# A change to a kernel

A Trainium2 kernel in raw Bass. Each change is traced through the code before it is run; then its result is given, and at the end why.

## The inputs

From the reference program:

~~~python
kernel_name = 'mk_seq_postln_d1_jaxref_r8_f4a712'
_drawn_inputs = setup_inputs
def setup_inputs(seed: int=0):
    np.random.seed(seed)
    _w = jnp.asarray
    def _L0_attn_setup():
        import jax, jax.numpy as jnp
        import numpy as np
        B, T, DM = (2, 256, 128)
        DH = 128
        NH = DM // DH
        ROTARY_BASE = 10000.0
        def fractional_rope(x, base):
            dh = x.shape[-1]
            rot, skip = jnp.split(x, 2, axis=-1)
            width = rot.shape[-1]
            half = width // 2
            t = rot.shape[-2]
            positions = jnp.arange(t)[:, None]
            dims = jnp.arange(half)
            ang_freqs = jnp.power(base, -dims / half)[None, :]
            radians = positions * ang_freqs
            cos = jnp.cos(radians).astype(x.dtype)
            sin = jnp.sin(radians).astype(x.dtype)
            even, odd = jnp.split(rot, 2, axis=-1)
            r_even = even * cos - odd * sin
            r_odd = even * sin + odd * cos
            return jnp.concatenate([r_even, r_odd, skip], axis=-1)
        key = jax.random.key(seed)
        ks = jax.random.split(key, 5)
        scale = (1.0 / DM) ** 0.5
        x = jax.random.normal(ks[0], (B, T, DM), dtype=jnp.float32)
        wq = jax.random.normal(ks[1], (NH, DM, DH), dtype=jnp.float32) * scale
        wk = jax.random.normal(ks[2], (NH, DM, DH), dtype=jnp.float32) * scale
        wv = jax.random.normal(ks[3], (NH, DM, DH), dtype=jnp.float32) * scale
        wo = jax.random.normal(ks[4], (NH * DH, DM), dtype=jnp.float32) * (1.0 / (NH * DH)) ** 0.5
        return {'x': x, 'wq': wq, 'wk': wk, 'wv': wv, 'wo': wo}
    _L0_attn_in = _L0_attn_setup()
    def _L0_ffn_setup():
        import jax, jax.numpy as jnp
        import numpy as np
        def _binarize(w):
            alpha = jax.lax.stop_gradient(jnp.mean(jnp.abs(w), axis=1, keepdims=True))
            bw = alpha * jnp.sign(w)
            return w + jax.lax.stop_gradient(bw - w)
        key = jax.random.key(seed)
        k1, k2, k3, k4, k5 = jax.random.split(key, 5)
        D, H = (128, 512)
        x = jax.random.normal(k1, (64, 196, D), dtype=jnp.float32)
        w1 = jax.random.normal(k2, (H, D), dtype=jnp.float32) * 0.02
        b1 = jax.random.normal(k3, (H,), dtype=jnp.float32) * 0.02
        w2 = jax.random.normal(k4, (D, H), dtype=jnp.float32) * 0.02
        b2 = jax.random.normal(k5, (D,), dtype=jnp.float32) * 0.02
        return {'x': x, 'w1': w1, 'b1': b1, 'w2': w2, 'b2': b2}
    _L0_ffn_in = _L0_ffn_setup()
    _d = {'L0_attn_x': _L0_attn_in['x'], 'L0_attn_wq': _L0_attn_in['wq'], 'L0_attn_wk': _L0_attn_in['wk'], 'L0_attn_wv': _L0_attn_in['wv'], 'L0_attn_wo': _L0_attn_in['wo'], 'L0_ffn_w1': _L0_ffn_in['w1'], 'L0_ffn_b1': _L0_ffn_in['b1'], 'L0_ffn_w2': _L0_ffn_in['w2'], 'L0_ffn_b2': _L0_ffn_in['b2']}
    _x0 = _d['L0_attn_x']
    _d['L0_attn_x'] = jax.random.normal(jax.random.fold_in(jax.random.key(seed), 1), (8, 1024, 128), dtype=_x0.dtype)
    del _x0
    return _d
def setup_inputs(seed=0):
    import zlib
    import numpy as np
    out = dict(_drawn_inputs(seed))
    spreads = {}
    factors = {'L0_attn_wq': 6.157, 'L0_attn_wk': 6.087, 'L0_ffn_b1': 8.0, 'L0_ffn_b2': 2.786}
    for name, (base, spread) in spreads.items():
        noise = np.random.default_rng([zlib.crc32(name.encode()), seed]).standard_normal(out[name].shape)
        drawn = base * np.exp(spread * noise) if base else spread * noise
        out[name] = jnp.asarray(drawn.astype(out[name].dtype))
    for name, factor in factors.items():
        out[name] = (out[name] * factor).astype(out[name].dtype)
    return out
~~~

## The kernel

This version passes the check below. Parts that the changes do not touch are left out, as marked.

~~~python
import numpy as np
import concourse.bass as bass
from concourse import mybir
from contextlib import ExitStack
F32 = mybir.dt.float32
F32R = mybir.dt.float32r
BF16 = mybir.dt.bfloat16
ALU = mybir.AluOpType
ACT = mybir.ActivationFunctionType
AX = mybir.AxisListType
LN_EPS = 1e-5
MASKED = -1e30
def attention_ffn_kernel(nc, x, wq, wk, wv, wo, w1, b1, w2, b2, cos_t, sin_t, out):
    B, T, D = x.shape
    H = w1.shape[0]
    P = 128
    NT = T // P
    NF = H // P
    BANK = 512
    TG = BANK // P
    NG = NT // TG
    ROT = D // 2
    BLK = 32
    NB = P // BLK
    QK = 2 * D
    GROUPS = (range(0, 4), range(4, NT))
    SPOT = {r: (g, rows[-1] - r) for g, rows in enumerate(GROUPS) for r in rows}
    SQUARES = [TG * rows[-1] + 1 for rows in GROUPS]
    GROUP_IN = 16 * NB * NB
    LN_STEPS = 8
    LN2_STEPS = 9
    LAST = B - 1
    LATE = GROUPS[1]
    SHARED = (LAST - 2, LAST - 1)
    BY_PE = {rc: n + 1 for n, rc in enumerate((r, c) for c in (0, LAST) for r in LATE)}
    ctx = ExitStack()
    with ctx:
        def sb(name, shape, dt=F32):
            return ctx.enter_context(nc.sbuf_tensor(name, shape, dt))
        def sem(name):
            return ctx.enter_context(nc.semaphore(name))
        ident = sb("ident", [P, P])
# ... lines 43 to 45 left out
        sin_sb = sb("sin_sb", [P, NT, ROT])
# ... lines 47 to 57 left out
        xT = sb("xT", [P, T])
        xT_hi = sb("xT_hi", [P, T], F32R)
        xT_lo = sb("xT_lo", [P, T], F32R)
# ... lines 61 to 65 left out
        xa = [sb(f"xa{i}", [P, NT, D]) for i in range(2)]
# ... lines 67 to 93 left out
        pairs = [ctx.enter_context(nc.psum_tensor(f"pair{i}", [P, 2 * BANK], F32)) for i in range(3)]
        banks = [ctx.enter_context(nc.psum_tensor(f"bank{i}", [P, BANK], F32)) for i in range(2)]
        pair_of, bank_of = {}, {}
        s_wvo_in, s_wq_in, s_wk_in, s_table_in, s_ffn_in = (
            sem(n) for n in ("s_wvo_in", "s_wq_in", "s_wk_in", "s_table_in", "s_ffn_in"))
        s_bias_in = sem("s_bias_in")
        s_xq_in = sem("s_xq_in")
        s_x0_in = [sem(f"s_x0_in{h}") for h in range(NG)]
        s_xa_in, s_stored = ([sem(f"{n}{i}") for i in range(2)] for n in ("s_xa_in", "s_stored"))
# ... lines 103 to 107 left out
        def sems(name, n):
            return [sem(f"{name}{i}") for i in range(n)]
        s_qk, s_qkT, s_score, s_px, s_attn = (
            sems("s_qk", NG), sems("s_qkT", 4), sems("s_score", NT), sems("s_px", NT), sems("s_attn", NG))
        s_x1T, s_up, s_down, s_yTok = sems("s_x1T", NG), sems("s_up", NF), sems("s_down", NG), sems("s_yTok", NG)
        s_xT_hi, s_tok, s_qkT_hi, s_exp, s_pxT = (
            sems("s_xT_hi", NG), sems("s_tok", NG), sems("s_qkT_hi", 4), sems("s_exp", NT), sems("s_pxT", NG))
        s_x1T_hi, s_gelu, s_hid_hi, s_yT = sems("s_x1T_hi", NG), sems("s_gelu", NF), sems("s_hid_hi", NF), sems("s_yT", NG)
        s_xT, s_rot_mul, s_qkT_lo, s_max, s_turned = (
            sems("s_xT", NG), sems("s_rot_mul", NG), sems("s_qkT_lo", 4), sems("s_max", NT), sems("s_turned", NT))
        s_rinv, s_res1, s_stat1, s_x1, s_x1T_lo = (
            sems("s_rinv", NG), sems("s_res1", NT), sems("s_stat1", NG), sems("s_x1", NG), sems("s_x1T_lo", NG))
# ... lines 120 to 124 left out
        s_xT_lo, s_rot_add, s_hid_lo, s_ln1, s_ln2 = (
            sems("s_xT_lo", NG), sems("s_rot_add", NG), sems("s_hid_lo", NF), sems("s_ln1", NG), sem("s_ln2"))
        def half(h):
            return slice(h * BANK, (h + 1) * BANK)
        def tiles(h):
            return range(TG * h, TG * (h + 1))
        def by_squares(r, c):
            return sum((r, i) not in BY_PE for i in range(c + 1))
        def carried(g, c):
            return (16 * NB if g == 0 else GROUP_IN) * by_squares(GROUPS[g][-1], c)
        def squares(r, first, last):
            return slice(SPOT[r][1] + TG * first, SPOT[r][1] + TG * last + 1, TG)
        def columns(r):
            first = BANK - (r + 1) * P // 2 if r == TG else 0
            return first, first + (r + 1) * P
        def live(c):
            return 0 <= c < B
        def tokens_of(c):
            return x[c].rearrange("(n p) d -> p n d", p=P)
        low_dram = nc.dram_tensor("low_squares", (P, NB, SQUARES[0], BLK), F32, kind="Internal").ap()
        block = ctx.enter_context(nc.Block())
        @block.sync
        def _(sp):
            def stripe(c, n):
                return (xq[n * BLK:(n + 1) * BLK, :].rearrange("j (m i) -> j m i", i=BLK),
                        x[c].rearrange("(m j) d -> j m d", j=BLK)[:, :, n * BLK:(n + 1) * BLK])
            sp.dma_start(xa[0][:, 0:TG, :], tokens_of(0)[:, 0:TG, :]).then_inc(s_x0_in[0], 16)
            sp.dma_start(w_raw[:, D:2 * D], wk[0]).then_inc(s_wk_in, 16)
            for n in range(NB):
                sp.dma_start(*stripe(1, n)).then_inc(s_xq_in, 16)
            sp.dma_start(wv_sb, wv[0]).then_inc(s_wvo_in, 16)
            sp.dma_start(wo_sb, wo).then_inc(s_wvo_in, 16)
            sp.dma_start(w1_sb, w1.rearrange("(p f) d -> p f d", f=NF)).then_inc(s_ffn_in, 16)
            sp.dma_start(w2_sb, w2).then_inc(s_ffn_in, 16)
            sp.dma_start(b1_sb[:, :], b1.rearrange("(p f) -> p f", f=NF)).then_inc(s_bias_in, 16)
            sp.dma_start(b2_sb[:, :], b2.rearrange("(p a) -> p a", a=1)).then_inc(s_bias_in, 16)
            def stripes(c):
                for h in range(NG):
                    sp.wait_ge(s_xT[h], c)
                for n in range(NB):
                    sp.dma_start(*stripe(c, n)).then_inc(s_xq_in, 16)
            def tokens(c):
                if c > 1:
                    sp.wait_ge(s_res1[NT - 1], c - 1)
                sp.dma_start(xa[c % 2][:, :, :], tokens_of(c)).then_inc(s_xa_in[c % 2], 16)
            def carry(g, c):
                if by_squares(GROUPS[g][-1], c) == 1:
                    sp.wait_ge(s_const, 5 + 4)
                sp.wait_ge(s_turned[GROUPS[g][-1]], by_squares(GROUPS[g][-1], c))
                if c > 0:
                    sp.wait_ge(s_px[GROUPS[g][-1]], c)
                for n in range(NB):
                    for k in range(NB):
                        sp.dma_start(probT[g][k * BLK:(k + 1) * BLK, n, :, :],
                                     turned[g][n * BLK:(n + 1) * BLK, k, :, :]).then_inc(s_probT_in[g], 16)
            def low_out(c):
                if c == 0:
                    sp.wait_ge(s_const, 5 + 4)
                else:
                    sp.wait_ge(s_probT_in[0], carried(0, c - 1))
                sp.wait_ge(s_turned[GROUPS[0][-1]], c + 1)
                sp.dma_start(low_dram, turned[0][:, :, :, :]).then_inc(s_low_out, 16)
            def low_in(c):
                sp.wait_ge(s_low_out, 16 * (c + 1))
                if c > 0:
                    sp.wait_ge(s_px[GROUPS[0][-1]], c)
                blocks = low_dram.rearrange("(n j) k m i -> k j n (m i)", j=BLK)
                for k in range(NB):
                    sp.dma_start(probT[0][k * BLK:(k + 1) * BLK, :, :, :].rearrange("j n m i -> j n (m i)"), blocks[k]
                                 ).then_inc(s_probT_in[0], 16)
            def store(c):
                sp.wait_ge(s_y, c + 1)
                if c in SHARED:
                    sp.wait_ge(s_y_pool, 1 + SHARED.index(c))
                sp.dma_start(out[c].rearrange("(n p) d -> p n d", p=P), res2[c % 2][:, :, :]).then_inc(s_stored[c % 2], 16)
            def store_half(h, c):
                sp.wait_ge(s_y_act, h + 1)
                sp.wait_ge(s_y_dve, h + 1)
                ts = slice(TG * h, TG * (h + 1))
                sp.dma_start(out[c].rearrange("(n p) d -> p n d", p=P)[:, ts, :], res2[c % 2][:, ts, :]
                             ).then_inc(s_stored[c % 2], 16)
            stripes(2)
            low_out(0)
            low_in(0)
            stripes(3)
            tokens(1)
            stripes(B - 4)
            low_out(1)
            low_in(1)
            carry(1, 1)
            tokens(2)
            stripes(B - 3)
            low_out(2)
            low_in(2)
            carry(1, 2)
            stripes(B - 2)
            tokens(3)
            low_out(3)
            low_in(3)
# ... lines 224 to 252 left out
        def _(pool):
            pool.memset(ident[:, :], 0.0).then_inc(s_const, 1)
            pool.wait_ge(s_const, 1)
            pool.affine_select(out=ident[:, :], in_=ident[:, :], compare_op=ALU.not_equal, fill=1.0,
# ... lines 257 to 267 left out
                def after(n):
                    pool.wait_ge(done, before + n)
# ... lines 270 to 277 left out
                pool.tensor_scalar(part, m2, 1.0 / D, LN_EPS, ALU.mult, ALU.add).then_inc(done, 1)
                after(4)
                pool.tensor_tensor(square, semi, semi, ALU.mult).then_inc(done, 1)
                after(6)
                pool.tensor_tensor(part, part, square, ALU.add).then_inc(done, 1)
                after(7)
                pool.tensor_tensor(rstd, part, minus_half[:, ts], ALU.pow).then_inc(done, 1)
            def xT_low(h, c):
                pool.wait_ge(s_xT_hi[h], c + 1)
                if c > 0:
                    pool.wait_ge(s_qk[h], c)
                pool.tensor_tensor(xT_lo[:, half(h)], xT[:, half(h)], xT_hi[:, half(h)].bitcast(F32),
                                   ALU.subtract).then_inc(s_xT_lo[h], 1)
            def rotation_sum(h, c):
                pool.wait_ge(s_rot_mul[h], c + 1)
                if c > 0:
                    pool.wait_ge(s_qkT[2 * h + 1], c)
                four = tok[:, TG * h:TG * (h + 1), :].rearrange("p n (j d) -> p n j d", d=D)
                pool.tensor_tensor(four[:, :, :, 0:ROT], rot_cos[:, h, :, :, :], rot_sin[:, h, :, :, :],
                                   ALU.add).then_inc(s_rot_add[h], 1)
            def first_factors(h, c):
                pool.wait_ge(s_stat1[h], c + 1)
                norm_factors(stat1, ln1, slice(TG * h, TG * (h + 1)), s_ln1[h], LN_STEPS * c, 1.0)
            def second_factors(c):
                pool.wait_ge(s_stat2[0], c + 1)
                pool.wait_ge(s_stat2[1], c + 1)
                if c > 0:
                    pool.wait_ge(s_y, c)
                norm_factors(stat2, ln2, slice(0, NT), s_ln2, LN2_STEPS * c, -1.0)
                pool.wait_ge(s_ln2, LN2_STEPS * c + LN_STEPS)
                pool.tensor_tensor(ln2[:, 6, :], ln2[:, 2, :], ln2[:, 7, :], ALU.mult).then_inc(s_ln2, 1)
            def first_rstd(h, c):
                ts = slice(TG * h, TG * (h + 1))
                pool.wait_ge(s_ln1[h], LN_STEPS * c + 3)
                pool.tensor_tensor(ln1[:, 7, ts], ln1[:, 5, ts], minus_half[:, ts], ALU.pow).then_inc(s_ln1[h], 1)
            def second_rstd(h, c):
                ts = slice(TG * h, TG * (h + 1))
                pool.wait_ge(s_ln2_end[h], 3)
                pool.tensor_tensor(ln2[:, 7, ts], ln2[:, 5, ts], minus_half[:, ts], ALU.pow).then_inc(s_ln2_end[h], 1)
                pool.wait_ge(s_ln2_end[h], 4)
                pool.tensor_tensor(ln2[:, 6, ts], ln2[:, 4, ts], ln2[:, 7, ts], ALU.mult).then_inc(s_ln2_end[h], 1)
            def second_norm(t, c):
                if t == TG:
                    pool.wait_ge(s_ln2, LN2_STEPS * (c + 1))
                ins = pool.tensor_scalar(res2[c % 2][:, t, :], res2[c % 2][:, t, :], ln2[:, 7, t:t + 1], ln2[:, 6, t:t + 1],
                                         ALU.mult, ALU.add)
                if t == NT - 1:
                    ins.then_inc(s_y_pool, 1)
            def hidden_low(j, c):
                pool.wait_ge(s_hid_hi[j], c + 1)
                if c > 0:
                    pool.wait_ge(s_down[NG - 1], c)
                pool.tensor_tensor(hid_lo[:, j, :], hid[:, j, :], hid_hi[:, j, :].bitcast(F32),
                                   ALU.subtract).then_inc(s_hid_lo[j], 1)
            xT_low(0, 1)
            xT_low(1, 1)
            rotation_sum(0, 1)
            rotation_sum(1, 1)
            xT_low(0, 2)
            xT_low(1, 2)
            rotation_sum(0, 2)
            xT_low(0, 3)
            xT_low(1, 3)
            first_factors(0, 0)
            rotation_sum(1, 2)
# ... lines 343 to 421 left out
        def _(pe):
            def keep_warm(n):
                for _ in range(n):
                    pe.matmul(pairs[2][:, 0:BANK], warm[:, 0:P], warm[:, :], start=True, stop=True)
            pe.wait_ge(s_warm, 1)
            keep_warm(8)
            pe.wait_ge(s_const, 2)
            def wait_freed(task, i, c):
                if task == "score":
                    pe.wait_ge(s_exp[i], c + 1)
                if task == "x0T":
                    pe.wait_ge(s_xT_lo[i], 1)
                if task == "wvo":
                    pe.wait_ge(s_prep, 2)
                if task == "qk":
                    pe.wait_ge(s_tok[i], c + 1)
                if task == "up":
                    pe.wait_ge(s_gelu[i], c + 1)
                if task == "up_half":
                    h, q = divmod(i, 2)
                    for j in (2 * q, 2 * q + 1):
                        pe.wait_ge(s_hid_lo[j], c + 1 + h)
                if task == "rowT":
                    pe.wait_ge(s_rowT_act, BY_PE[i, c])
                    pe.wait_ge(s_rowT_dve, BY_PE[i, c])
                if task == "px":
                    pe.wait_ge(s_pxT[i], c + 1)
                if task == "attn":
                    pe.wait_ge(s_res1[TG * i + TG - 1], c + 1)
                if task == "down":
                    pe.wait_ge(s_yT[i], c + 1)
# ... lines 453 to 458 left out
                if task == "yTok":
                    pe.wait_ge(s_res2[i], c + 1)
            def next_pair(*task):
                pair_of[task] = pairs[len(pair_of) % len(pairs)]
                if len(pair_of) > len(pairs):
                    wait_freed(*list(pair_of)[-1 - len(pairs)])
                return pair_of[task]
            def next_bank(*task):
                bank_of[task] = banks[len(bank_of) % len(banks)]
                if len(bank_of) > len(banks):
                    wait_freed(*list(bank_of)[-1 - len(banks)])
                return bank_of[task]
            def turn_x0(h):
                pe.wait_ge(s_x0_in[h], 16)
                dst = next_bank("x0T", h, 0)
                for t in range(TG):
                    ins = pe.transpose(dst[:, t * P:(t + 1) * P], xa[0][:, TG * h + t, :], ident[:, :])
                ins.then_inc(s_xT[h], 1)
            def setup_turn_wv():
                pe.wait_ge(s_wvo_in, 32)
                pe.transpose(next_bank("wvo", 0, 0)[:, 0:P], wv_sb, ident[:, :]).then_inc(s_prep_pe, 1)
            def setup_wvo():
                pe.wait_ge(s_prep, 1)
                pe.matmul(bank_of["wvo", 0, 0][:, P:P + D], wvT, wo_sb, start=True, stop=True).then_inc(s_prep_pe, 1)
            def fill(n):
                if len(pair_of) >= len(pairs):
                    wait_freed(*list(pair_of)[-len(pairs)])
                for _ in range(n):
                    pe.matmul(pairs[len(pair_of) % len(pairs)][:, 0:BANK], warm[:, 0:P], warm[:, :], start=True, stop=True)
            def setup_turn_sgn1():
                pe.wait_ge(s_signs, 1)
                dst = next_bank("sgn", 0, 0)
                for f in range(NF):
                    ins = pe.transpose(dst[:, f * P:(f + 1) * P], sgn1[:, f, :], ident[:, :])
                ins.then_inc(s_signs_pe, 1)
            def setup_turn_sgn2():
                pe.wait_ge(s_signs, 2)
                dst = next_bank("sgn", 1, 0)
                blocks = sgn2.rearrange("d (p f) -> d f p", f=NF)
                for f in range(NF):
                    ins = pe.transpose(dst[:, f * P:(f + 1) * P], blocks[:, f, :], ident[:, :])
                ins.then_inc(s_signs_pe, 1)
            def scores(r, c):
                for n in (0, 1) if r < TG else (2, 3):
                    pe.wait_ge(s_qkT_lo[n], c + 1)
                dst = next_pair("score", r, c)
                me = slice(r * P, (r + 1) * P)
                parts = [(qkT_hi, qkT_hi), (qkT_hi, qkT_lo), (qkT_lo, qkT_hi)]
                first, last = columns(r)
                for lo, hi in ((first, min(last, BANK)), (BANK, last)):
                    if lo >= hi:
                        continue
                    for n, (qp, kp) in enumerate(parts):
                        ins = pe.matmul(dst[:, lo:hi], qp[:, 0, me], kp[:, 1, lo - first:hi - first],
                                        start=n == 0, stop=n == 2)
                ins.then_inc(s_score[r], 1)
            def weigh_group(g, first, last, c):
                rows = GROUPS[g]
                if first == 0:
# ... lines 518 to 520 left out
                    elif g == 0:
                        pe.wait_ge(s_xa_in[c % 2], 16 * ((c + 1) // 2))
                    pe.wait_ge(s_probT_in[g], carried(g, c))
                    next_bank("px", g, c)
# ... lines 525 to 542 left out
            def project_out(h, c):
                if c == 0 and h == 0:
                    pe.wait_ge(s_prep, 2)
                pe.wait_ge(s_pxT[h], c + 1)
                dst = next_bank("attn", h, c)
                for t in range(TG):
                    ins = pe.matmul(dst[:, t * D:(t + 1) * D], pxT[:, TG * (h + 1) - 1 - t, :], wvo[:, :], start=True, stop=True)
                ins.then_inc(s_attn[h], 1)
            def turn_x1(h, c):
                pe.wait_ge(s_x1[h], c + 1)
                dst = next_bank("x1T", h, c)
                for t in range(TG):
                    ins = pe.transpose(dst[:, t * P:(t + 1) * P], x1[c % 2][:, TG * h + t, :], ident[:, :])
                ins.then_inc(s_x1T[h], 1)
            def up(j, c):
# ... lines 558 to 566 left out
                ins.then_inc(s_up[j], 1)
            def project(h, c):
                pe.wait_ge(s_xT_lo[h], c + 1)
                if c == 0 and h == 0:
                    pe.wait_ge(s_wqk, 2)
                dst = next_pair("qk", h, c)
                for n in range(TG):
                    me = slice((TG * h + n) * P, (TG * h + n + 1) * P)
                    cols = slice(n * QK, (n + 1) * QK)
                    pe.matmul(dst[:, cols], xT_hi[:, me], w_hi[:, :], start=True, stop=False)
                    pe.matmul(dst[:, cols], xT_hi[:, me], w_lo[:, :], start=False, stop=False)
                    ins = pe.matmul(dst[:, cols], xT_lo[:, me], w_hi[:, :], start=False, stop=True)
                ins.then_inc(s_qk[h], 1)
            def turn_qk(n, c):
                pe.wait_ge(s_rot_add[n // 2], c + 1)
                pe.wait_ge(s_tok[n // 2], c + 1)
                dst = next_bank("qkT", n, c)
                for t in range(TG):
                    ins = pe.transpose(dst[:, t * P:(t + 1) * P],
                                       tok[:, TG * (n // 2) + t, (n % 2) * D:(n % 2 + 1) * D], ident[:, :])
                ins.then_inc(s_qkT[n], 1)
            def down(h, c):
                dst = next_bank("down", h, c)
                for j in range(NF):
                    pe.wait_ge(s_hid_lo[j], c + 1)
                    pe.matmul(dst[:, :], sgn2T[:, j, :], hid_hi[:, j, half(h)], start=j == 0, stop=False)
                    ins = pe.matmul(dst[:, :], sgn2T[:, j, :], hid_lo[:, j, half(h)], start=False, stop=j == NF - 1)
                ins.then_inc(s_down[h], 1)
            def turn_row(r, c):
                pe.wait_ge(s_exp[r], c + 1)
                dst = next_pair("rowT", r, c)
                for j in range(r + 1):
                    ins = pe.transpose(dst[:, j * P:(j + 1) * P], prob[r % 3][:, j * P:(j + 1) * P], ident[:, :])
                ins.then_inc(s_rowT, 1)
            def up_half(h, q, c):
                pe.wait_ge(s_x1T_lo[h], c + 1)
                dst = next_pair("up_half", 2 * h + q, c)
                for k in range(2):
                    j = 2 * q + k
                    pe.matmul(dst[:, half(k)], sgn1T[:, j, :], x1T_hi[:, half(h)], start=True, stop=False)
                    ins = pe.matmul(dst[:, half(k)], sgn1T[:, j, :], x1T_lo[:, half(h)], start=False, stop=True)
                ins.then_inc(s_up[2 * h + q], 1)
            def down_quarter(j, h, c):
                if j == 0:
                    next_bank("down", h, c)
                dst = bank_of["down", h, c]
                pe.wait_ge(s_hid_lo[j], c + 1 + h)
                pe.matmul(dst[:, :], sgn2T[:, j, :], hid_hi[:, j, half(h)], start=j == 0, stop=False)
                ins = pe.matmul(dst[:, :], sgn2T[:, j, :], hid_lo[:, j, half(h)], start=False, stop=j == NF - 1)
                if j == NF - 1:
                    ins.then_inc(s_down[h], 1)
            def turn_y(h, c):
                pe.wait_ge(s_yT[h], c + 1)
                dst = next_bank("yTok", h, c)
                for t in range(TG):
                    me = slice((TG * h + t) * P, (TG * h + t + 1) * P)
                    ins = pe.transpose(dst[:, t * P:(t + 1) * P], yT[:, me], ident[:, :])
                ins.then_inc(s_yTok[h], 1)
            turn_x0(0)
            turn_x0(1)
            keep_warm(4)
            project(0, 0)
            project(1, 0)
            keep_warm(3)
            turn_qk(0, 0)
            turn_qk(1, 0)
            keep_warm(6)
            setup_turn_wv()
            scores(0, 0)
            scores(1, 0)
            fill(2)
            turn_qk(2, 0)
            scores(2, 0)
            scores(3, 0)
            setup_wvo()
            project(0, 1)
            turn_qk(3, 0)
            project(1, 1)
            setup_turn_sgn1()
            setup_turn_sgn2()
            scores(4, 0)
            scores(5, 0)
            scores(6, 0)
            scores(7, 0)
            turn_qk(0, 1)
# ... lines 652 to 882 left out
            turn_y(0, B - 1)
            down_quarter(2, 1, B - 1)
            down_quarter(3, 1, B - 1)
            turn_y(1, B - 1)
        @block.scalar
        def _(act):
            act.dma_start(w_raw[:, 0:D], wq[0]).then_inc(s_wq_in, 16)
            act.dma_start(xa[0][:, TG:NT, :], tokens_of(0)[:, TG:NT, :]).then_inc(s_x0_in[1], 16)
            act.dma_start(cos_sb[:, :, :], cos_t).then_inc(s_table_in, 16)
            act.dma_start(sin_sb[:, :, :], sin_t).then_inc(s_table_in, 16)
            def exponentials(r, c):
                act.wait_ge(s_max[r], c + 1)
                if c > 0 and r % TG == 0:
                    act.wait_ge(s_rinv[r // TG], c)
                if r >= 3 or c > 0:
                    last = (r - 3, c) if r >= 3 else ((6, 7, 5)[r], c - 1)
                    if last in BY_PE:
                        act.wait_ge(s_rowT, BY_PE[last])
                    else:
                        act.wait_ge(s_turned[last[0]], by_squares(*last))
                act.activation(prob[r % 3][:, 0:(r + 1) * P], pair_of["score", r, c][:, slice(*columns(r))], ACT.Exp,
                               scale=-1.0, bias=negmax[:, r:r + 1], accum_out=rowsum[:, r:r + 1]).then_inc(s_exp[r], 1)
            def setup_signs():
                act.wait_ge(s_ffn_in, 16 * 2)
                act.activation(sgn1, w1_sb, ACT.Sign).then_inc(s_signs, 1)
                act.activation(sgn2, w2_sb, ACT.Sign).then_inc(s_signs, 1)
            def setup_magnitudes():
                act.wait_ge(s_ffn_in, 16 * 2)
                for f in range(NF):
                    act.activation(magnitude[:, 0, f * D:(f + 1) * D], w1_sb[:, f, :], ACT.Abs, scale=1.0 / D,
                                   accum_out=alpha1[:, f:f + 1])
                act.activation(magnitude[:, 1, :], w2_sb, ACT.Abs, scale=1.0 / H, accum_out=alpha2[:, 0:1]).then_inc(s_sums, 1)
            def setup_weights():
                act.wait_ge(s_bias_in, 16 * 2)
                act.wait_ge(s_signs_pe, 1)
                act.activation(sgn1T[:, :, :].rearrange("p f m -> p (f m)"), bank_of["sgn", 0, 0][:, :], ACT.Copy)
                act.wait_ge(s_signs_pe, 2)
                act.wait_ge(s_sums, 2)
                act.activation(sgn2T[:, :, :].rearrange("p f m -> p (f m)"), bank_of["sgn", 1, 0][:, :], ACT.Copy
                               ).then_inc(s_weights, 1)
            def xT_high(h, c):
                act.wait_ge(s_xT[h], c + 1)
                if c > 0:
                    act.wait_ge(s_qk[h], c)
                src = bank_of["x0T", h, 0][:, :] if c == 0 else xT[:, half(h)]
                act.activation(xT_hi[:, half(h)], src, ACT.Copy).then_inc(s_xT_hi[h], 1)
            def tok_copy(h, c):
                act.wait_ge(s_rot_mul[h], c + 1)
                if c > 0:
                    act.wait_ge(s_qkT[2 * h + 1], c)
                act.activation(tok[:, TG * h:TG * (h + 1), :].rearrange("p n (j d) -> p n j d", d=D)[:, :, :, ROT:D],
                               pair_of["qk", h, c][:, :].rearrange("p (n j d) -> p n j d", j=2, d=D)[:, :, :, ROT:D],
                               ACT.Copy).then_inc(s_tok[h], 1)
            def pxT_copy(h, c):
                act.wait_ge(s_px[TG * h + TG - 1], c + 1)
                if c > 0:
                    act.wait_ge(s_attn[h], c)
                act.activation(pxT[:, TG * h:TG * (h + 1), :].rearrange("p n c -> p (n c)"), bank_of["px", h, c][:, :],
                               ACT.Copy).then_inc(s_pxT[h], 1)
            def qkT_high(n, c):
                act.wait_ge(s_qkT[n], c + 1)
                if c > 0 and n == 0:
                    act.wait_ge(s_score[NT - 1], c)
                act.activation(qkT_hi[:, n % 2, half(n // 2)], bank_of["qkT", n, c][:, :], ACT.Copy).then_inc(s_qkT_hi[n], 1)
            def x1T_high(h, c):
                act.wait_ge(s_x1T[h], c + 1)
                if c > 0:
                    act.wait_ge(s_up[NF - 1], c)
                act.activation(x1T_hi[:, half(h)], bank_of["x1T", h, c][:, :], ACT.Copy).then_inc(s_x1T_hi[h], 1)
            def gelu(j, c):
                act.wait_ge(s_up[j], c + 1)
                if c > 0:
                    act.wait_ge(s_hid_lo[j], c)
                act.activation(hid[:, j, :], pair_of["up", j, c][:, :], ACT.Gelu, bias=b1_sb[:, j:j + 1],
                               scale=alpha1[:, j:j + 1]).then_inc(s_gelu[j], 1)
            def hidden_high(j, c):
                act.wait_ge(s_gelu[j], c + 1)
                if c > 0:
                    act.wait_ge(s_down[NG - 1], c)
                act.activation(hid_hi[:, j, :], hid[:, j, :], ACT.Copy).then_inc(s_hid_hi[j], 1)
            def gelu_half(h, j, c):
                act.wait_ge(s_up[2 * h + j // 2], c + 1)
                mine = pair_of["up_half", 2 * h + j // 2, c][:, half(j % 2)]
                act.activation(mine, mine, ACT.Gelu, bias=b1_sb[:, j:j + 1], scale=alpha1[:, j:j + 1]
                               ).then_inc(s_gelu[j], 1)
            def hidden_high_half(h, j, c):
                act.wait_ge(s_gelu[j], c + 1 + h)
                act.wait_ge(s_down[NG - 1], c)
                act.activation(hid_hi[:, j, half(h)], pair_of["up_half", 2 * h + j // 2, c][:, half(j % 2)],
                               ACT.Copy).then_inc(s_hid_hi[j], 1)
            def y_half(h, c):
                act.wait_ge(s_down[h], c + 1)
                if c > 0:
                    act.wait_ge(s_yTok[h], c)
                act.activation(yT[:, half(h)], bank_of["down", h, c][:, :], ACT.Identity, bias=b2_sb[:, 0:1],
                               scale=alpha2[:, 0:1]).then_inc(s_yT[h], 1)
# ... lines 979 to 989 left out
            def row_copy(r, c):
                g = SPOT[r][0]
                act.wait_ge(s_rowT, BY_PE[r, c])
                if c > 0:
                    act.wait_ge(s_px[NT - 1], c)
                act.activation(probT[g][:, :, squares(r, 0, TG - 1), :].rearrange("p n m j -> p m n j"),
                               pair_of["rowT", r, c][:, 0:BANK].rearrange("p (m n j) -> p m n j", n=NB, j=BLK),
                               ACT.Copy).then_inc(s_rowT_act, 1)
            xT_high(0, 0)
            xT_high(1, 0)
            tok_copy(0, 0)
            qkT_high(0, 0)
            qkT_high(1, 0)
            tok_copy(1, 0)
            xT_high(0, 1)
            setup_signs()
            exponentials(0, 0)
            exponentials(1, 0)
            xT_high(1, 1)
            exponentials(2, 0)
            exponentials(3, 0)
            qkT_high(2, 0)
            qkT_high(3, 0)
            setup_magnitudes()
            tok_copy(0, 1)
            tok_copy(1, 1)
            exponentials(4, 0)
            setup_weights()
# ... lines 1018 to 1307 left out
        def _(dve):
            def setup_wvT():
                dve.wait_ge(s_prep_pe, 1)
                dve.tensor_copy(wvT, bank_of["wvo", 0, 0][:, 0:P]).then_inc(s_prep, 1)
            def setup_wqk():
                q_part = w_raw[:, 0:D]
                dve.wait_ge(s_wq_in, 16)
                dve.tensor_scalar(q_part, q_part, 1.0 / D, None, ALU.mult).then_inc(s_sums, 1)
                dve.wait_ge(s_wk_in, 16)
                dve.wait_ge(s_sums, 1)
                dve.tensor_copy(w_hi[:, :], w_raw).then_inc(s_wqk, 1)
                dve.wait_ge(s_wqk, 1)
                dve.tensor_tensor(w_lo[:, :], w_raw, w_hi[:, :].bitcast(F32),
                                  ALU.subtract).then_inc(s_wqk, 1)
            def setup_wvo():
                dve.wait_ge(s_prep_pe, 2)
                dve.tensor_copy(wvo[:, :], bank_of["wvo", 0, 0][:, P:P + D]).then_inc(s_prep, 1)
            def row_max(r, c):
                dve.wait_ge(s_score[r], c + 1)
                if r == 0 and c == 0:
                    dve.wait_ge(s_const, 5)
                mine = pair_of["score", r, c][:, slice(*columns(r))]
                dve.tensor_tensor_reduce(mine, mine, mask_row[:, T - (r + 1) * P:T], -1.0, -MASKED, ALU.add, ALU.min,
                                         negmax[:, r:r + 1]).then_inc(s_max[r], 1)
            def turn_row(r, c):
                dve.wait_ge(s_exp[r], c + 1)
                if r == GROUPS[0][0] and c > 0:
                    dve.wait_ge(s_low_out, 16 * c)
                if r == GROUPS[1][0] and by_squares(r, c) > 1:
                    dve.wait_ge(s_probT_in[1], carried(1, c - 1))
                g = SPOT[r][0]
                dve.transpose(turned[g][:, :, squares(r, 0, r), :].rearrange("p k m j -> p m k j"),
                              prob[r % 3][:, 0:(r + 1) * P].rearrange("p (m k j) -> p m k j", k=NB, j=BLK)
                              ).then_inc(s_turned[r], 1)
            def reciprocals(h, c):
                rows = slice(TG * h, TG * (h + 1))
                dve.wait_ge(s_exp[TG * h + TG - 1], c + 1)
                if c > 0:
                    dve.wait_ge(s_res1[TG * h + TG - 1], c)
                dve.reciprocal(rinv[:, rows], rowsum[:, rows]).then_inc(s_rinv[h], 1)
            def residual1(r, c):
                if r % TG == 0:
                    dve.wait_ge(s_rinv[r // TG], c + 1)
                    dve.wait_ge(s_attn[r // TG], c + 1)
                    if c > 0:
                        dve.wait_ge(s_x1[r // TG], c)
                me = slice((r % TG) * D, (r % TG + 1) * D)
                dve.scalar_tensor_tensor(res1[:, r, :], bank_of["attn", r // TG, c][:, me], rinv[:, r:r + 1],
                                         xa[c % 2][:, r, :], ALU.mult, ALU.add).then_inc(s_res1[r], 1)
            def statistics1(r, c):
                dve.wait_ge(s_res1[r], c + 1)
                ins = dve.bn_stats(stat1[:, r, :], res1[:, r, :])
                if r % TG == TG - 1:
                    ins.then_inc(s_stat1[r // TG], 1)
            def first_norm(t, c):
                if t % TG == 0:
                    dve.wait_ge(s_ln1[t // TG], LN_STEPS * c + (4 if c == LAST else LN_STEPS))
                    if c > 1:
                        dve.wait_ge(s_res2[t // TG], c - 1)
                ins = dve.tensor_scalar(x1[c % 2][:, t, :], res1[:, t, :], ln1[:, 2, t:t + 1], ln1[:, 7, t:t + 1],
                                        ALU.subtract, ALU.mult)
                if t % TG == TG - 1:
                    ins.then_inc(s_x1[t // TG], 1)
            def row_copy(r, c):
                g = SPOT[r][0]
                dve.wait_ge(s_rowT, BY_PE[r, c])
                if c > 0:
                    dve.wait_ge(s_px[NT - 1], c)
                dve.tensor_copy(probT[g][:, :, squares(r, TG, r), :].rearrange("p n m j -> p m n j"),
                                pair_of["rowT", r, c][:, BANK:(r + 1) * P].rearrange("p (m n j) -> p m n j", n=NB, j=BLK)
                                ).then_inc(s_rowT_dve, 1)
            def hidden_high_half(h, j, c):
                dve.wait_ge(s_gelu[j], c + 1 + h)
                dve.wait_ge(s_down[NG - 1], c)
                dve.tensor_copy(hid_hi[:, j, half(h)], pair_of["up_half", 2 * h + j // 2, c][:, half(j % 2)]
                                ).then_inc(s_hid_hi[j], 1)
            def hidden_low_half(h, j, c):
                dve.wait_ge(s_hid_hi[j], c + 1 + h)
                dve.tensor_tensor(hid_lo[:, j, half(h)], pair_of["up_half", 2 * h + j // 2, c][:, half(j % 2)],
                                  hid_hi[:, j, half(h)].bitcast(F32), ALU.subtract).then_inc(s_hid_lo[j], 1)
            def means(stat, ln, h, done, before):
                ts = slice(TG * h, TG * (h + 1))
                for t in tiles(h):
                    ins = dve.bn_aggr(ln[:, 2:4, t], stat[:, t, :])
                ins.then_inc(done, 1)
                dve.wait_ge(done, before + 1)
                dve.tensor_scalar(ln[:, 4, ts], ln[:, 2, ts], -1.0, None, ALU.mult).then_inc(done, 1)
                dve.tensor_scalar(ln[:, 5, ts], ln[:, 3, ts], LN_EPS, None, ALU.add).then_inc(done, 1)
            def first_means(h, c):
                dve.wait_ge(s_stat1[h], c + 1)
                if h == 0:
                    dve.wait_ge(s_x1[NG - 1], c)
                dve.wait_ge(s_ln1[h], LN_STEPS * c)
                means(stat1, ln1, h, s_ln1[h], LN_STEPS * c)
            def second_means(h, c):
                dve.wait_ge(s_stat2[h], c + 1)
                if h == 0:
                    dve.wait_ge(s_y, c)
                    dve.wait_ge(s_y_pool, len(SHARED))
                    dve.wait_ge(s_ln2, LN2_STEPS * c)
                means(stat2, ln2, h, s_ln2_end[h], 0)
            def second_norm(t, c):
                if t % TG == 2:
                    dve.wait_ge(s_ln2_end[t // TG], 5)
                ins = dve.tensor_scalar(res2[c % 2][:, t, :], res2[c % 2][:, t, :], ln2[:, 7, t:t + 1], ln2[:, 6, t:t + 1],
                                        ALU.mult, ALU.add)
                if t % TG == 3:
                    ins.then_inc(s_y_dve, 1)
            def x1T_low(h, c):
                dve.wait_ge(s_x1T_hi[h], c + 1)
                dve.tensor_tensor(x1T_lo[:, half(h)], bank_of["x1T", h, c][:, :], x1T_hi[:, half(h)].bitcast(F32),
                                  ALU.subtract).then_inc(s_x1T_lo[h], 1)
            def residual2(h, c):
                dve.wait_ge(s_yTok[h], c + 1)
                if h == 0 and c > 1:
                    dve.wait_ge(s_stored[c % 2], 16 * (c // 2))
                dve.tensor_tensor(res2[c % 2][:, TG * h:TG * (h + 1), :],
                                  bank_of["yTok", h, c][:, :].rearrange("p (n d) -> p n d", d=D),
                                  x1[c % 2][:, TG * h:TG * (h + 1), :], ALU.add).then_inc(s_res2[h], 1)
            def statistics2(h, c):
                dve.wait_ge(s_res2[h], c + 1)
                if h == 0 and c > 0:
                    dve.wait_ge(s_ln2, LN2_STEPS * c)
                for t in tiles(h):
                    ins = dve.bn_stats(stat2[:, t, :], res2[c % 2][:, t, :])
                ins.then_inc(s_stat2[h], 1)
            def x_squares(h, c):
                if h == 0:
                    dve.wait_ge(s_xq_in, 16 * NB * c)
                if c > 1:
                    dve.wait_ge(s_xT_lo[h], c)
                dve.transpose(xT[:, half(h)], xq[:, half(h)]).then_inc(s_xT[h], 1)
            def first_rotation_sum(h):
                dve.wait_ge(s_rot_mul[h], 1)
                four = tok[:, TG * h:TG * (h + 1), :].rearrange("p n (j d) -> p n j d", d=D)
                dve.tensor_tensor(four[:, :, :, 0:ROT], rot_cos[:, h, :, :, :], rot_sin[:, h, :, :, :],
                                  ALU.add).then_inc(s_rot_add[h], 1)
            def x0T_low(h):
                dve.wait_ge(s_xT_hi[h], 1)
                dve.tensor_tensor(xT_lo[:, half(h)], bank_of["x0T", h, 0][:, :], xT_hi[:, half(h)].bitcast(F32),
                                  ALU.subtract).then_inc(s_xT_lo[h], 1)
            def rotate(h, c):
                if c == 0 and h == 0:
                    dve.wait_ge(s_table_in, 32)
                dve.wait_ge(s_qk[h], c + 1)
                if c > 0:
                    dve.wait_ge(s_rot_add[h], c)
                rows = slice(TG * h, TG * (h + 1))
                def both(table):
                    return table.unsqueeze(2).broadcast_to([P, TG, 2, table.shape[-1]])
                turning = pair_of["qk", h, c][:, :].rearrange("p (n j d) -> p n j d", j=2, d=D)[:, :, :, 0:ROT]
                dve.tensor_tensor(rot_cos[:, h, :, :, :], turning, both(cos_sb[:, rows, :]), ALU.mult)
                dve.tensor_tensor(rot_sin[:, h, :, :, 0:BLK], turning[:, :, :, BLK:ROT], both(sin_sb[:, rows, 0:BLK]),
                                  ALU.mult)
                dve.tensor_tensor(rot_sin[:, h, :, :, BLK:ROT], turning[:, :, :, 0:BLK], both(sin_sb[:, rows, BLK:ROT]),
                                  ALU.mult).then_inc(s_rot_mul[h], 1)
            def qkT_low(n, c):
                dve.wait_ge(s_qkT_hi[n], c + 1)
                dve.tensor_tensor(qkT_lo[:, n % 2, half(n // 2)], bank_of["qkT", n, c][:, :],
                                  qkT_hi[:, n % 2, half(n // 2)].bitcast(F32), ALU.subtract).then_inc(s_qkT_lo[n], 1)
            dve.memset(warm[:, :], 0.0).then_inc(s_warm, 1)
            setup_wqk()
            x0T_low(0)
            x0T_low(1)
            rotate(0, 0)
            first_rotation_sum(0)
            rotate(1, 0)
            x_squares(0, 1)
            qkT_low(0, 0)
            qkT_low(1, 0)
            first_rotation_sum(1)
            setup_wvT()
            row_max(0, 0)
            row_max(1, 0)
            x_squares(1, 1)
            turn_row(0, 0)
            row_max(2, 0)
            row_max(3, 0)
            setup_wvo()
            turn_row(1, 0)
            turn_row(2, 0)
            turn_row(3, 0)
            qkT_low(2, 0)
            qkT_low(3, 0)
# ... lines 1492 to 1939 left out
def rotation_tables(T, D, base=10000.0):
    P = 128
    half = D // 4
    freqs = np.power(np.float32(base), -np.arange(half, dtype=np.float32) / np.float32(half), dtype=np.float32)
    radians = np.arange(T, dtype=np.float32)[:, None] * freqs[None, :]
    cos, sin = np.cos(radians), np.sin(radians)
    tables = []
    for halves in ((cos, cos), (-sin, sin)):
        rows = np.concatenate(halves, axis=1).reshape(T // P, P, 2 * half)
        tables.append(np.ascontiguousarray(rows.transpose(1, 0, 2)))
    return tables
_INS = ['L0_attn_x', 'L0_attn_wq', 'L0_attn_wk', 'L0_attn_wv', 'L0_attn_wo',
        'L0_ffn_w1', 'L0_ffn_b1', 'L0_ffn_w2', 'L0_ffn_b2']
def kernel(**inputs):
# ... lines 1954 to 1959 left out
    for name, a in given.items():
        arrays[f"in_{name}_dram"] = a
        args.append(nc.dram_tensor(f"in_{name}_dram", a.shape, mybir.dt.from_np(a.dtype), kind="ExternalInput").ap())
    shape = given['L0_attn_x'].shape
    args.append(nc.dram_tensor("out_0_dram", shape, F32, kind="ExternalOutput").ap())
# ... lines 1965 to 1968 left out
~~~

## The check

Each version is built for the chip and then run in the instruction-level simulator with its race detector on. The run must end, and the outputs must be finite and agree with the reference within bounds. A version can fail by a data race, a semaphore race, a deadlock, NaN or inf, wrong values, a read of memory that it has not written, or a refusal by the build. The simulator fills memory that was never written with NaN and refuses most reads of bytes that still belong to an earlier tile.

## Change 1, to the kernel above

~~~diff
--- before.py
+++ after.py
@@ -150,8 +150,8 @@
                         x[c].rearrange("(m j) d -> j m d", j=BLK)[:, :, n * BLK:(n + 1) * BLK])
             sp.dma_start(xa[0][:, 0:TG, :], tokens_of(0)[:, 0:TG, :]).then_inc(s_x0_in[0], 16)
             sp.dma_start(w_raw[:, D:2 * D], wk[0]).then_inc(s_wk_in, 16)
-            for n in range(NB):
-                sp.dma_start(*stripe(1, n)).then_inc(s_xq_in, 16)
+            sp.dma_start(sin_sb[:, :, :], sin_t).then_inc(s_table_in, 16)
+            sp.dma_start(xa[1][:, :, :], tokens_of(1)).then_inc(s_xa_in[1], 16)
             sp.dma_start(wv_sb, wv[0]).then_inc(s_wvo_in, 16)
             sp.dma_start(wo_sb, wo).then_inc(s_wvo_in, 16)
             sp.dma_start(w1_sb, w1.rearrange("(p f) d -> p f d", f=NF)).then_inc(s_ffn_in, 16)
@@ -159,13 +159,13 @@
             sp.dma_start(b1_sb[:, :], b1.rearrange("(p f) -> p f", f=NF)).then_inc(s_bias_in, 16)
             sp.dma_start(b2_sb[:, :], b2.rearrange("(p a) -> p a", a=1)).then_inc(s_bias_in, 16)
             def stripes(c):
-                for h in range(NG):
-                    sp.wait_ge(s_xT[h], c)
+                if c > 2:
+                    for h in range(NG):
+                        sp.wait_ge(s_xT[h], c)
                 for n in range(NB):
                     sp.dma_start(*stripe(c, n)).then_inc(s_xq_in, 16)
             def tokens(c):
-                if c > 1:
-                    sp.wait_ge(s_res1[NT - 1], c - 1)
+                sp.wait_ge(s_res1[NT - 1], c - 1)
                 sp.dma_start(xa[c % 2][:, :, :], tokens_of(c)).then_inc(s_xa_in[c % 2], 16)
             def carry(g, c):
                 if by_squares(GROUPS[g][-1], c) == 1:
@@ -207,7 +207,6 @@
             low_out(0)
             low_in(0)
             stripes(3)
-            tokens(1)
             stripes(B - 4)
             low_out(1)
             low_in(1)
@@ -284,8 +283,7 @@
                 pool.tensor_tensor(rstd, part, minus_half[:, ts], ALU.pow).then_inc(done, 1)
             def xT_low(h, c):
                 pool.wait_ge(s_xT_hi[h], c + 1)
-                if c > 0:
-                    pool.wait_ge(s_qk[h], c)
+                pool.wait_ge(s_qk[h], c)
                 pool.tensor_tensor(xT_lo[:, half(h)], xT[:, half(h)], xT_hi[:, half(h)].bitcast(F32),
                                    ALU.subtract).then_inc(s_xT_lo[h], 1)
             def rotation_sum(h, c):
@@ -329,8 +327,6 @@
                     pool.wait_ge(s_down[NG - 1], c)
                 pool.tensor_tensor(hid_lo[:, j, :], hid[:, j, :], hid_hi[:, j, :].bitcast(F32),
                                    ALU.subtract).then_inc(s_hid_lo[j], 1)
-            xT_low(0, 1)
-            xT_low(1, 1)
             rotation_sum(0, 1)
             rotation_sum(1, 1)
             xT_low(0, 2)
@@ -431,6 +427,9 @@
                     pe.wait_ge(s_exp[i], c + 1)
                 if task == "x0T":
                     pe.wait_ge(s_xT_lo[i], 1)
+                if task == "xbT":
+                    for h in range(NG):
+                        pe.wait_ge(s_xT_lo[h], c + 1)
                 if task == "wvo":
                     pe.wait_ge(s_prep, 2)
                 if task == "qk":
@@ -473,6 +472,14 @@
                 dst = next_bank("x0T", h, 0)
                 for t in range(TG):
                     ins = pe.transpose(dst[:, t * P:(t + 1) * P], xa[0][:, TG * h + t, :], ident[:, :])
+                ins.then_inc(s_xT[h], 1)
+            def turn_x_early(h):
+                if h == 0:
+                    pe.wait_ge(s_xa_in[1], 16)
+                    next_pair("xbT", 0, 1)
+                dst = pair_of["xbT", 0, 1]
+                for t in tiles(h):
+                    ins = pe.transpose(dst[:, t * P:(t + 1) * P], xa[1][:, t, :], ident[:, :])
                 ins.then_inc(s_xT[h], 1)
             def setup_turn_wv():
                 pe.wait_ge(s_wvo_in, 32)
@@ -627,19 +634,18 @@
             keep_warm(4)
             project(0, 0)
             project(1, 0)
-            keep_warm(3)
+            turn_x_early(0)
             turn_qk(0, 0)
             turn_qk(1, 0)
-            keep_warm(6)
+            turn_x_early(1)
             setup_turn_wv()
+            project(0, 1)
             scores(0, 0)
             scores(1, 0)
-            fill(2)
             turn_qk(2, 0)
             scores(2, 0)
             scores(3, 0)
             setup_wvo()
-            project(0, 1)
             turn_qk(3, 0)
             project(1, 1)
             setup_turn_sgn1()
@@ -889,7 +895,6 @@
             act.dma_start(w_raw[:, 0:D], wq[0]).then_inc(s_wq_in, 16)
             act.dma_start(xa[0][:, TG:NT, :], tokens_of(0)[:, TG:NT, :]).then_inc(s_x0_in[1], 16)
             act.dma_start(cos_sb[:, :, :], cos_t).then_inc(s_table_in, 16)
-            act.dma_start(sin_sb[:, :, :], sin_t).then_inc(s_table_in, 16)
             def exponentials(r, c):
                 act.wait_ge(s_max[r], c + 1)
                 if c > 0 and r % TG == 0:
@@ -924,7 +929,12 @@
                 act.wait_ge(s_xT[h], c + 1)
                 if c > 0:
                     act.wait_ge(s_qk[h], c)
-                src = bank_of["x0T", h, 0][:, :] if c == 0 else xT[:, half(h)]
+                if c == 0:
+                    src = bank_of["x0T", h, 0][:, :]
+                elif c == 1:
+                    src = pair_of["xbT", 0, 1][:, half(h)]
+                else:
+                    src = xT[:, half(h)]
                 act.activation(xT_hi[:, half(h)], src, ACT.Copy).then_inc(s_xT_hi[h], 1)
             def tok_copy(h, c):
                 act.wait_ge(s_rot_mul[h], c + 1)
@@ -998,14 +1008,14 @@
             xT_high(0, 0)
             xT_high(1, 0)
             tok_copy(0, 0)
+            xT_high(0, 1)
             qkT_high(0, 0)
             qkT_high(1, 0)
             tok_copy(1, 0)
-            xT_high(0, 1)
+            xT_high(1, 1)
             setup_signs()
             exponentials(0, 0)
             exponentials(1, 0)
-            xT_high(1, 1)
             exponentials(2, 0)
             exponentials(3, 0)
             qkT_high(2, 0)
@@ -1433,8 +1443,8 @@
                 ins.then_inc(s_stat2[h], 1)
             def x_squares(h, c):
                 if h == 0:
-                    dve.wait_ge(s_xq_in, 16 * NB * c)
-                if c > 1:
+                    dve.wait_ge(s_xq_in, 16 * NB * (c - 1))
+                if c > 2:
                     dve.wait_ge(s_xT_lo[h], c)
                 dve.transpose(xT[:, half(h)], xq[:, half(h)]).then_inc(s_xT[h], 1)
             def first_rotation_sum(h):
@@ -1442,9 +1452,12 @@
                 four = tok[:, TG * h:TG * (h + 1), :].rearrange("p n (j d) -> p n j d", d=D)
                 dve.tensor_tensor(four[:, :, :, 0:ROT], rot_cos[:, h, :, :, :], rot_sin[:, h, :, :, :],
                                   ALU.add).then_inc(s_rot_add[h], 1)
-            def x0T_low(h):
-                dve.wait_ge(s_xT_hi[h], 1)
-                dve.tensor_tensor(xT_lo[:, half(h)], bank_of["x0T", h, 0][:, :], xT_hi[:, half(h)].bitcast(F32),
+            def xT_low_early(h, c):
+                dve.wait_ge(s_xT_hi[h], c + 1)
+                if c > 0:
+                    dve.wait_ge(s_qk[h], c)
+                src = bank_of["x0T", h, 0][:, :] if c == 0 else pair_of["xbT", 0, 1][:, half(h)]
+                dve.tensor_tensor(xT_lo[:, half(h)], src, xT_hi[:, half(h)].bitcast(F32),
                                   ALU.subtract).then_inc(s_xT_lo[h], 1)
             def rotate(h, c):
                 if c == 0 and h == 0:
@@ -1467,19 +1480,19 @@
                                   qkT_hi[:, n % 2, half(n // 2)].bitcast(F32), ALU.subtract).then_inc(s_qkT_lo[n], 1)
             dve.memset(warm[:, :], 0.0).then_inc(s_warm, 1)
             setup_wqk()
-            x0T_low(0)
-            x0T_low(1)
+            xT_low_early(0, 0)
+            xT_low_early(1, 0)
             rotate(0, 0)
             first_rotation_sum(0)
             rotate(1, 0)
-            x_squares(0, 1)
+            xT_low_early(0, 1)
             qkT_low(0, 0)
             qkT_low(1, 0)
+            xT_low_early(1, 1)
+            row_max(0, 0)
             first_rotation_sum(1)
             setup_wvT()
-            row_max(0, 0)
             row_max(1, 0)
-            x_squares(1, 1)
             turn_row(0, 0)
             row_max(2, 0)
             row_max(3, 0)
~~~

### Trace

1. The hunks, in order.
- SP start: `stripe(1, n)` goes; `sin_sb` (s_table_in) and `xa[1]` (s_xa_in[1]) are loaded instead.
- `stripes`: the s_xT wait is kept for c > 2 only. `tokens`: its wait becomes unconditional. `tokens(1)` is removed from the SP sequence.
- Pool: `xT_low` always waits on s_qk; the calls for c = 1 go.
- PE `wait_freed`: new task "xbT", waiting on s_xT_lo[0] and s_xT_lo[1].
- PE: new `turn_x_early`, transposing `xa[1]` into a pair and incrementing s_xT[h].
- PE sequence: two `keep_warm` calls and `fill(2)` go; `turn_x_early(0)` and `(1)` come in; `project(0, 1)` moves ahead of `scores(0, 0)`.
- ACT: the `sin_sb` load goes; `xT_high` at c = 1 reads the "xbT" pair; `xT_high(0, 1)` and `(1, 1)` move earlier.
- DVE: `x_squares` counts shift by one; `x0T_low` becomes `xT_low_early(h, c)`; `x_squares(h, 1)` goes; `row_max(0, 0)` moves up.

2. SP loads. Does `dve.wait_ge(s_table_in, 32)` in `rotate(0, 0)` still see both tables? `cos_sb` gives 16 from ACT and `sin_sb` 16 from SP, so only the full 32 passes. For `xa[1]`, `pe.wait_ge(s_xa_in[1], 16)` needs the full increment of the early load. The next write, `tokens(3)`, waits `s_res1[7] >= 2`, that is, after `residual1(7, 1)`. `tokens(2)` waits for 1, as before. Both buffers are written before their first reads.

3. Stripe counts. `stripes(2)` has no wait, and `xq` now has no earlier user. It adds 4 x 16 = 64; `x_squares(0, 2)` waits 16 x 4 x (2 - 1) = 64. `stripes(3)` waits s_xT[h] >= 3. Increments of s_xT[h] are `turn_x0` (1), `turn_x_early` (2), `x_squares(h, 2)` (3), so 3 means the `xq` half has been read. The last, c = 7, waits 16 x 4 x 6 = 384, the total of stripes 2 to 7. The numbers agree.

4. Can `x_squares(h, 2)` raise s_xT[h] before the PE's second increment? On the DVE, `xT_low_early(1, 1)` stands before the unprinted tail that must hold `x_squares(h, 2)`, and it waits `s_xT_hi[1] >= 2`, which ACT raises only after `act.wait_ge(s_xT[h], 2)`. The same holds for h = 0. Two engines share the semaphore, but in a fixed order.

5. `xT` with c = 2: `if c > 2` drops the s_xT_lo wait. Nothing reads `xT` before c = 2 now, since `xT_high(h, 1)` and `xT_low_early(h, 1)` read the pair. At c = 3 the wait is s_xT_lo[h] >= 3: two from the DVE, one from Pool's `xT_low(h, 2)`. Closed by that wait.

6. `xT_hi` and `xT_lo` rewritten for c = 1. `xT_high(h, 1)` waits `s_qk[h] >= 1` and `xT_low_early(h, 1)` does too, so the matmuls of `project(h, 0)` have finished reading. fp32 PSUM reads on ACT and DVE are legal, and `xT_low_early` takes one PSUM input and one SBUF input, within the limit of one PSUM tensor input.

7. Bank conflict in the xbT pair? `turn_x_early(h)` writes `dst[:, t * P:(t + 1) * P]` for t in tiles(h): columns 0..511 for h = 0 and 512..1023 for h = 1. Those are two 2 KiB banks. ACT reads `half(0)` only after s_xT[0] = 2, while the PE writes the other bank. The Trainium skill makes the bank the unit of a PSUM collision, so the two do not meet. ACT then DVE on one half are ordered by s_xT_hi. Earlier `keep_warm` writes to `pairs[2]` precede on the PE itself, whose matmuls complete in program order.

8. Pair rotation, redone by hand. `next_pair` picks `pairs[len(pair_of) % 3]` and frees the entry three earlier.
- 0: qk(0,0), pair 0. 1: qk(1,0), pair 1. 2: xbT(0,1), pair 2.
- 3: qk(0,1), pair 0, waits for qk(0,0): s_tok[0] >= 1.
- 4: score(0,0), pair 1, waits for qk(1,0): s_tok[1] >= 1.
- 5: score(1,0), pair 2, waits for xbT: s_xT_lo[0] and [1] >= 2.
- 6: score(2,0), pair 0, waits for qk(0,1): `pe.wait_ge(s_tok[i], c + 1)`, s_tok[0] >= 2.

Before the change, qk(0,1) was entry 6, after score(3,0), and freed score(1,0). Now a score of chunk 0 depends on a qk of chunk 1.

9. Do the earlier waits pass? Entry 3: `project(0, 1)` also needs s_xT_lo[0] >= 2, from `xT_low_early(0, 1)`, after `rotate(1, 0)` on the DVE and `xT_high(0, 1)` on ACT, which follows `tok_copy(0, 0)`. Nothing there needs a score. Entry 4 needs `tok_copy(1, 0)`, printed before the exponentials. Entry 5 needs `xT_low_early(1, 1)`, printed before `row_max(0, 0)`. `turn_qk(2, 0)` needs `first_rotation_sum(1)`, which follows `row_max(0, 0)`, whose score is already issued; its bank's freeing lines are left out. So nothing printed stops the PE before `scores(2, 0)`.

10. Who raises s_tok[0] to 2? The only printed increment is `tok_copy(h, c)` on ACT, `.then_inc(s_tok[h], 1)`, and the second is `tok_copy(0, 1)`. The ACT sequence after the change reads: `exponentials(0, 0)`, `exponentials(1, 0)`, `exponentials(2, 0)`, `exponentials(3, 0)`, `qkT_high(2, 0)`, `qkT_high(3, 0)`, `setup_magnitudes()`, `tok_copy(0, 1)`. No hunk moves `tok_copy(0, 1)`.
- `exponentials(2, 0)` begins with `act.wait_ge(s_max[2], 1)`.
- s_max[2] comes from `row_max(2, 0)`, which begins `dve.wait_ge(s_score[2], 1)`.
- s_score[2] comes from `scores(2, 0)`, on the PE behind s_tok[0] >= 2.

The ring PE -> ACT -> DVE -> PE closes, each engine waiting in its own program order.

11. Could anything else let the PE through? `tok_copy(0, 1)` itself also needs s_rot_mul[0] >= 2 from `rotate(0, 1)`, and the printed DVE sequence has `row_max(2, 0)` with no `rotate(0, 1)` before it. So the DVE leg blocks too: a second ring, with the same root. The wait is unconditional, since entry 6 always has `len(pair_of)` = 7 > 3.

12. Weighing. The counts, buffers and banks of the new transposed path hold in the printed lines. The moved `project(0, 1)` puts qk(0,1) into pair 0 just ahead of score(2,0), while the ACT and DVE sequences still release it only after score(2,0) is consumed. This is certain on every schedule, and no earlier race was found. Forecast: PE, ACT and DVE stop for ever at `scores(2, 0)`, `exponentials(2, 0)` and `row_max(2, 0)`, a deadlock.

Verdict before the run: it deadlocks (chance of passing: 3 in 100).

### Result

The version deadlocked.

~~~text
DeadlockException: Deadlock detected!
simulate(): machine quiescent with 23 timeline(s) still parked — deadlock:
  core 0 I-2792: parked on SemWait { wait: SyncWait { sync_type: semaphore, id: 199, ant_name: Some("s_max2"), wait_mode: sem_ge_imm, wait_value: Some(1), wait_reg: None }, receive_overhead_ns: 8 }
  core 0 I-330: parked on SemWait { wait: SyncWait { sync_type: semaphore, id: 191, ant_name: Some("s_rot_mul0"), wait_mode: sem_ge_imm, wait_value: Some(2), wait_reg: None }, receive_overhead_ns: 8 }
  core 0 I-3607: parked on SemWait { wait: SyncWait { sync_type: semaphore, id: 133, ant_name: Some("s_score2"), wait_mode: sem_ge_imm, wait_value: Some(1), wait_reg: None }, receive_overhead_ns: 7 }
[cut]
~~~

## Trying a fix

Step 10 found this ring: PE at s_tok[0] >= 2 before `scores(2, 0)`, the parked s_score2 and s_max2 on DVE and ACT. The s_rot_mul0 >= 2 wait is likely Pool's `rotation_sum(0, 1)`; the rest is cut. qk(0, 1) must again follow score(3, 0) in the pairs.

~~~diff
--- before.py
+++ after.py
@@ -640,5 +640,4 @@
             turn_x_early(1)
             setup_turn_wv()
-            project(0, 1)
             scores(0, 0)
             scores(1, 0)
@@ -647,4 +646,5 @@
             scores(3, 0)
             setup_wvo()
+            project(0, 1)
             turn_qk(3, 0)
             project(1, 1)
~~~

After xbT the scores 0 to 3 take entries 3 to 6 and qk(0, 1) entry 7. They wait for s_tok[0], s_tok[1], both s_xT_lo, s_exp[0] and s_exp[1], none needing `tok_copy(0, 1)`. Later tasks keep their order and their freed partners, only on shifted pairs. The early transpose and its readers stay. The risk is a second fault in left-out lines, such as a fixed use of one pair; it looks small. Chance of passing: 90 in 100.

The patched version passed the check.

The pass confirms that the patched version ends with right values in the simulator; it was not run on a chip. The patch cures the fault and keeps the early transposes, but gives up the early place of `project(0, 1)`. "qk(0, 1) must again follow score(3, 0)" is too strong: by the printed lines score(1, 0) is enough, as scores 2 and 3 then free scores 0 and 1.

## Why change 1 failed

The rule comes from the code: `next_pair` makes each task wait for the one three entries back, so the release of that entry may not stand, in any engine's order, behind a wait for the new task's result. Before the change `project(0, 1)` came after `scores(3, 0)`, so scores 0 to 3 freed no pair of chunk 1.

A chip would be harmed as well (not run): the Trainium skill's page on debugging hangs names unsatisfiable semaphore waits as a cause.

The trace in hindsight. The forecast was right, and by the real cause. Steps 8 and 10 decided it, and both hold. Recounted, the entry numbers, s_tok values and stripe total of 384 hold. Step 4 rests on "the unprinted tail", and step 9 leaves one bank's freeing lines open; the parked waits are consistent with the PE getting as far as `scores(2, 0)`. The pass of the patched version bears out, within the simulator, the counts and banks of steps 2 to 7, whose lines the patch leaves alone.

To carry over. When a change inserts or moves a user of a rotating buffer, renumber the rotation, and for that user and each later one check that the engine which frees its slot can reach that increment without needing the result of the waiting instruction or of one behind it on the same engine.
